# A change to a kernel

A Trainium2 kernel in raw Bass. Each change is traced through the code before it is run; then its result is given, and at the end why.

## The inputs

From the reference program:

~~~python
kernel_name = 'mk_lm_tower_d1_tok_ids768_r4_3e7bb3'
~~~

The reference program's inputs, by name, type and shape:

~~~text
x: int32 [64, 128]
fside_BSS_adj_cooc: float32 [64, 128, 128]
itok_BS_1_30519: int32 [64, 128]
fside_BSS_adj_het: float32 [64, 128, 128]
itok_BS_0_30521: int32 [64, 128]
fside_BSS_adj_isg: float32 [64, 128, 128]
itok_BS_1_30520: int32 [64, 128]
L0_tok_word_emb: float32 [30522, 192]
L0_tok_pos_emb: float32 [128, 192]
L0_tok_W_cooc: float32 [16, 192]
L0_tok_b_cooc: float32 [16]
L0_tok_W_het: float32 [16, 192]
L0_tok_b_het: float32 [16]
L0_tok_W_isg: float32 [16, 192]
L0_tok_b_isg: float32 [16]
L0_tok_W_proj: float32 [192, 240]
L0_tok_b_proj: float32 [192]
L0_tok_ln_gamma: float32 [192]
L0_tok_ln_beta: float32 [192]
L0_attn_w1: float32 [16, 3]
L0_attn_b1: float32 [16]
L0_attn_w2: float32 [16, 16]
L0_attn_b2: float32 [16]
L0_attn_w3: float32 [192, 16]
L0_attn_b3: float32 [192]
L0_attn_freq: float32 [16]
L0_attn_deltas_abs: float32 [192]
L0_attn_bias: float32 [192]
L0_ffn_Wr: float32 [8, 192]
L0_ffn_Wi: float32 [8, 768, 192]
L0_ffn_bi: float32 [8, 768]
L0_ffn_Wo: float32 [8, 192, 768]
L0_ffn_bo: float32 [8, 192]
~~~

## The kernel

This version passes the check below. Parts that the changes do not touch are left out, as marked.

~~~python
from contextlib import ExitStack
import concourse.bass as bass
from concourse import mybir
B, S, D = 64, 128, 192
V = 30522
GRAPHS, GD = 3, 16
E, F = 8, 768
D0 = 128
D1 = D - D0
PG = D1 + GRAPHS * GD
Q = 4
NQ = B // Q
FC = F // 128
WE = 2 * F + FC * D
BLOB = WE + FC + D
XROW = 2 * D + 4
TS = 256
NT = 2 * B * S // TS + E
NC = NT * TS // 128
CC = 8
NCH = D // CC
RING = 4
P8 = 2 * Q
KG = GRAPHS * Q
GRP = 16
W3 = 3
PICKS = 4
NFFT = 2 * S
EPS_TOK, EPS_LN = 1e-12, 1e-5
TWO_PI = 6.283185307179586
C1 = 6.28125
C2 = 0.0019350051879882812
C3 = TWO_PI - C1 - C2
MAGIC = 12582912.0
SPARE = TS
def tower(nc, t, out):
    fp32, bf16, i32, u32 = mybir.dt.float32, mybir.dt.bfloat16, mybir.dt.int32, mybir.dt.uint32
    ALU, ACT, AX = mybir.AluOpType, mybir.ActivationFunctionType, mybir.AxisListType
    ctx = ExitStack()
    with ctx:
        def sb(name, shape, dt=fp32):
            return ctx.enter_context(nc.sbuf_tensor(name, shape, dt))
        def sem(name):
            return ctx.enter_context(nc.semaphore(name))
        def repeat(ap, at, n):
            dims = [list(d) for d in ap.ap]
            dims.insert(at, [0, n])
            return bass.AP(tensor=ap.tensor, offset=ap.offset, ap=dims)
        def reverse(ap):
            dims = [list(d) for d in ap.ap]
            step, n = dims[-1]
            dims[-1] = [-step, n]
            return bass.AP(tensor=ap.tensor, offset=ap.offset + step * (n - 1), ap=dims)
        def after(eng, semaphore, value):
            if not isinstance(value, int) or value > 0:
                eng.wait_ge(semaphore, value)
        def steps(eng, n, body, first=1, last=0):
            for it in range(first):
                body(it)
            with eng.Fori(first, n - last) as it:
                body(it)
            for it in range(n - last, n):
                body(it)
        out_rows = out[0:B * S, :].rearrange("(b s) d -> b s d", s=S)
        kpad_d = nc.dram_tensor("kpad_d", (D, NFFT), fp32).ap()
        xtab_d = nc.dram_tensor("xtab_d", (B * S, XROW // 2), fp32).ap()
        blob_d = nc.dram_tensor("blob_d", (E, 128, BLOB), fp32).ap()
# ... lines 68 to 72 left out
        iota_f = sb("iota_f", [128, 256])
# ... lines 74 to 80 left out
        posb = sb("posb", [128, D])
        gamma = sb("gamma", [128, D])
        beta = sb("beta", [128, D])
        wg = sb("wg", [128, 2, GRAPHS, GRAPHS * GD])
        gbias = sb("gbias", [128, 1])
        wr = sb("wr", [128, 2, E])
        filt = sb("filt", [128, 2, 4])
        small = sb("small", [16, 3 + 16 + 16 + D + 128])
        kT = sb("kT", [128, 2, NFFT])
        emb_g = sb("emb_g", [128, 2, Q, D])
        ev_g = sb("ev_g", [128, 2, GRAPHS, Q, D])
        adj_s = sb("adj_s", [128, 2, GRAPHS, Q, 128])
        grow_s = sb("grow_s", [2 * KG, D])
# ... lines 94 to 102 left out
        stats = sb("stats", [128, GRP, 6])
        mv = sb("mv", [128, GRP, 2])
# ... lines 105 to 107 left out
        ln3 = sb("ln3", [128, 2, B])
        Hs = sb("Hs", [128, B, D])
        U = sb("U", [128, D * B])
        Ut = U[:, :].rearrange("p (c b) -> p c b", b=B)
        wst = sb("wst", [128, WE])
        blob = sb("blob", [128, BLOB])
        xn = U[:, 0:2 * Q * D].rearrange("p (a q d) -> p a q d", a=2, q=Q)
        xrow_f = U[:, 2 * Q * D:2 * Q * D + Q * XROW].rearrange("p (a q x) -> p a q x", a=2, q=Q)
        xrow = U[:, 2 * Q * D:2 * Q * D + Q * XROW].bitcast(bf16).rearrange("p (a q x) -> p a q x", a=2, q=Q)
        old_adj = adj_s[:, :, :, :, :].rearrange("p a j q h -> p (a j q h)")
        xnT0 = old_adj[:, 0:Q * 128]
        xnT1 = old_adj[0:D1, Q * 128:2 * Q * 128]
        lg = sb("lg", [128, Q, E])
        top = sb("top", [128, 2, Q, E])
        topi = sb("topi", [128, Q, E], u32)
        wsm = sb("wsm", [128, 2, 4, Q])
        e01 = sb("e01", [128, 2, B])
        rt = ev_g[:, :, :, :, :].rearrange("p a g q d -> p (a g q d)")
        toep = rt[:, 0:RING * CC * 128].rearrange("p (a c t) -> p a c t", a=RING, c=CC)
        at = [0]
        def carve(n):
            at[0] += n
            assert at[0] <= 2 * GRAPHS * Q * D
            return rt[:, at[0] - n:at[0]]
# ... lines 132 to 136 left out
        cnt = carve(4 * E).rearrange("p (a e) -> p a e", a=4)
# ... lines 138 to 148 left out
        eidf = carve(NT * E).rearrange("p (t e) -> p t e", e=E)
        eidr = carve(NT)
        eid = sb("eid", [1, NT], i32)
# ... lines 152 to 157 left out
        def carve_h(n):
            at_h[0] += n
            assert at_h[0] <= D * B
            return flat[:, at_h[0] - n:at_h[0]]
# ... lines 162 to 171 left out
        bank = [ctx.enter_context(nc.psum_tensor(f"bank{i}", [128, 512], fp32)) for i in range(8)]
# ... lines 173 to 204 left out
        moments_done = sem("moments_done")
# ... lines 206 to 208 left out
        w_out = sem("w_out")
        toep_in = [sem(f"toep_in{s}") for s in range(RING)]
        turned = sem("turned")
        conv = sem("conv")
        conv_read = sem("conv_read")
        ln_done = sem("ln_done")
        hi_done = sem("hi_done")
        lo_done = sem("lo_done")
        xrow_out = [sem(f"xrow_out{p}") for p in range(2)]
        h_out = sem("h_out")
        xn_t = sem("xn_t")
        xnT_ready = sem("xnT_ready")
        logits = sem("logits")
        gap_ready = sem("gap_ready")
        exp_done = sem("exp_done")
        wts_done = sem("wts_done")
        hot_ready = sem("hot_ready")
        ranks = sem("ranks")
        hots_ready = sem("hots_ready")
        pick_used = sem("pick_used")
        table = sem("table")
        ids_done = sem("ids_done")
        wb_in = [sem(f"wb_in{w}") for w in range(W3)]
        stage_done = sem("stage_done")
        xg_in = [sem(f"xg_in{w}") for w in range(W3)]
# ... lines 234 to 243 left out
        N_LOADS = 27
        @block.sync
        def _(sp):
            n = [0]
            def load(dst, src):
                n[0] += 1
                sp.dma_start(dst, src).then_inc(loaded, 16)
            sp.dma_start(ids_i[:, :, :], t["ids"].rearrange("p (j b) -> p j b", j=1 + GRAPHS)).then_inc(ids_in, 16)
            load(cst[:, :], t["cst"])
# ... lines 253 to 273 left out
            def load_adj(i, p):
                for j in range(GRAPHS):
                    sp.dma_start(adj_s[:, p, j, :, :],
                                 t["adj"][j][bass.ds(i * Q, Q), :, :].rearrange("b g h -> g b h")).then_inc(adj_in[p], 16)
            load_adj(0, 0)
            load_adj(1, 1)
# ... lines 280 to 283 left out
            sp.wait_ge(kready, 2)
            sp.dma_start(kpad_d[0:D0, :], kT[:, 0, :]).then_inc(kpad_stored, 16)
            sp.dma_start(kpad_d[D0:D, :], kT[0:D1, 1, :]).then_inc(kpad_stored, 16)
            sp.wait_ge(kpad_stored, 32)
            def load_toep(c, s):
                src = bass.AP(tensor=kpad_d.tensor, offset=c * (CC * NFFT), ap=[[1, 128], [NFFT, CC], [1, 128]])
                sp.dma_start(toep[:, s, :, :], src).then_inc(toep_in[s], 16)
            sp.wait_ge(gvec, NQ)
            for s in range(RING):
                load_toep(s, s)
            with sp.Fori(1, NCH // RING) as it:
                for s in range(RING):
                    sp.wait_ge(turned, it * RING + s + 1 - RING)
                    load_toep(it * RING + s, s)
            def store_rows(i, p):
                sp.dma_start(out_rows[bass.ds(i * Q, Q), :, :].rearrange("b s d -> s b d"),
                             Hs[:, bass.ds(i * Q, Q), :]).then_inc(h_out, 16)
                sp.wait_ge(wts_done, i + 1)
                sp.wait_ge(lo_done, i + 1)
                sp.dma_start(xtab_d[bass.ds(i * (Q * S), Q * S), :].rearrange("(b s) x -> s b x", s=S),
                             xrow_f[:, p, :, :]).then_inc(xrow_out[p], 16)
            sp.wait_ge(cast_done, 1)
            sp.dma_start(out[B * S:B * S + SPARE, :].rearrange("(a p) d -> p a d", a=2),
                         zero_f[:, :, :]).then_inc(h_out, 16)
            sp.wait_ge(conv_read, NCH)
            with sp.Fori(0, NQ // 2) as it:
                for p in range(2):
                    store_rows(2 * it + p, p)
            sp.wait_ge(w_out, 16 * E)
            for p in range(2):
                sp.wait_ge(xrow_out[p], 16 * (NQ // 2))
            sp.wait_ge(ids_done, 1)
            def expert(q):
                return sp.value_load(eid[0:1, bass.ds(q, 1)], min_val=0, max_val=E - 1)
            def load_w(e, w):
                sp.dma_start(wbuf[w], blob_d[bass.ds(e, 1), :, :].rearrange("e p x -> p (e x)")).then_inc(wb_in[w], 16)
            for w in range(W3):
                load_w(expert(w), w)
            with sp.Fori(1, NT // W3) as it:
                for w in range(W3):
# ... lines 324 to 328 left out
                    with sp.Else():
                        sp.sem_inc(wb_in[w], 16)
            sp.wait_ge(h_out, 16 * (NQ + 1))
            for h in range(2):
                sp.wait_ge(scat[h], 16 * NT)
        @block.gpsimd
        def _(pool):
            def gathers(i, p):
                if not (isinstance(i, int) and i < 2):
                    pool.wait_ge(gvec, i - 1)
                nc.gpsimd.tensor_copy(idx[:, p, :].rearrange("p (j b) -> p j b", b=Q), ids_i[:, :, bass.ds(i * Q, Q)]).then_inc(idx_staged, 1)
                pool.wait_ge(idx_staged, i + 1)
                pool.sem_inc(pool_turn, 1)
                for b in range(Q):
                    pool.indirect_dma_start(emb_g[:, p, b, :], None, t["word_emb"],
                                            bass.IndirectOffsetOnAxis(ap=idx[:, p, b:b + 1], axis=0)).then_inc(emb_in[p], 16)
                for j in range(GRAPHS):
                    for b in range(Q):
                        k = (1 + j) * Q + b
                        pool.indirect_dma_start(ev_g[:, p, j, b, :], None, t["word_emb"],
                                                bass.IndirectOffsetOnAxis(ap=idx[:, p, k:k + 1], axis=0)).then_inc(ev_in[p], 16)
            pool.wait_ge(ids_in, 16)
            gathers(0, 0)
            gathers(1, 1)
            with pool.Fori(1, NQ // 2) as it:
                for p in range(2):
                    gathers(2 * it + p, p)
            def low(i, p):
                after(pool, xrow_out[p], 8 * (i - p))
                pool.wait_ge(hi_done, i + 1)
                nc.gpsimd.tensor_tensor(xrow[:, p, :, D:D + D1], xn[:, p, :, D0:D], xrow[:, p, :, D0:D], ALU.subtract)
                nc.gpsimd.tensor_tensor(xrow[:, p, :, D + D1:2 * D], xn[:, p, :, 0:D0], xrow[:, p, :, 0:D0], ALU.subtract).then_inc(lo_done, 1)
            def lows(it):
                for p in range(2):
                    low(2 * it + p, p)
            steps(pool, NQ // 2, lows)
            def fetch(q, w):
                pool.wait_ge(stage_done, q + 1)
                pool.sem_inc(pool_turn, 1)
                for h in range(2):
                    pool.indirect_dma_start(xg_f[:, w, h, :], None, xtab_d,
                                            bass.IndirectOffsetOnAxis(ap=gi[:, w, h:h + 1], axis=0)).then_inc(xg_in[w], 16)
            def add_rows(q, p):
                for h in range(2):
                    after(pool, scat[h], 16 * q)
                pool.wait_ge(yo_ready, q + 1)
                pool.sem_inc(pool_turn, 1)
                for h in range(2):
                    pool.indirect_dma_start(out, bass.IndirectOffsetOnAxis(ap=si[:, p, h:h + 1], axis=0), yo[:, p, h, :], None,
                                            compute_op=ALU.add).then_inc(scat[h], 16)
            for p in range(2):
                pool.wait_ge(xrow_out[p], 16 * (NQ // 2))
            pool.wait_ge(h_out, 16 * (NQ + 1))
            fetch(0, 0)
            fetch(1, 1)
            def tiles(it):
                for w in range(W3):
                    q = W3 * it + w
                    if not (isinstance(q, int) and q + 2 >= NT):
                        fetch(q + 2, (w + 2) % W3)
                    if not (isinstance(q, int) and q < 2):
                        add_rows(q - 2, (w + 1) % W3)
# ... lines 391 to 394 left out
        def _(pe):
            mm = nc.tensor.matmul
            pe.wait_ge(loaded, 16 * N_LOADS)
            z = small[0:3, 35 + D:35 + D + 128]
            mm(bank[0][0:16, 0:128], small[0:3, 0:16], z, start=True, stop=True).then_inc(filt_step, 1)
            nc.tensor.transpose(bank[1][:, 0:128], pos[:, 0:D0], cst[:, 0:128])
            nc.tensor.transpose(bank[1][0:D1, 128:256], pos[:, D0:D], cst[:, 0:128]).then_inc(pos_t, 1)
            pe.wait_ge(pos_ts, 1)
            mm(bank[2][:, 0:D], posT0[:, :], wp0[:, :], start=True, stop=False)
            mm(bank[2][:, 0:D], posT1[:, :], wp1[0:D1, :], start=False, stop=True).then_inc(pos_t, 1)
            pe.wait_ge(filt_in, 1)
            mm(bank[0][0:16, 128:256], small[:, 16:32], sinb[:, 3, :], start=True, stop=True).then_inc(filt_step, 1)
            pe.wait_ge(filt_in, 2)
            mm(bank[0][:, 256:384], small[:, 32:32 + D0], sinb[:, 4, :], start=True, stop=True)
            mm(bank[0][0:D1, 384:512], small[:, 32 + D0:32 + D], sinb[:, 4, :], start=True, stop=True).then_inc(filt_step, 1)
            pe.wait_ge(kready, 2)
            pe.wait_ge(pos_done, 1)
# ... lines 412 to 456 left out
            steps(pe, NQ // 2, pair)
            pe.wait_ge(rows_done, NQ // 2)
            def chunk(it, s):
                c = it * RING + s
                pe.wait_ge(turned, c + 1)
                for k in range(CC):
                    n = 2 if k < CC - 1 else 1
                    last = mm(bank[6 + s % 2][:, k * B:(k + n) * B], tp[:, s % 2, k, :],
                              Ut[:, bass.ds(c * CC + k, n), :].rearrange("p c b -> p (c b)"), start=True, stop=True)
                last.then_inc(conv, 1)
            for s in range(RING):
                if s >= 2:
                    pe.wait_ge(conv_read, s - 1)
                chunk(0, s)
            with pe.Fori(1, NCH // RING) as it:
                for s in range(RING):
                    pe.wait_ge(conv_read, it * RING + s - 1)
                    chunk(it, s)
            def route(it, p):
                i = 2 * it + p
                pe.wait_ge(ln_done, i + 1)
                after(pe, xnT_ready, i)
                for b in range(Q):
                    nc.tensor.transpose(bank[1][:, b * 128:(b + 1) * 128], xn[:, p, b, 0:D0], ident[:, :])
                    last = nc.tensor.transpose(bank[2][0:D1, b * 128:(b + 1) * 128], xn[:, p, b, D0:D], ident[:, :])
                last.then_inc(xn_t, 1)
                pe.wait_ge(xnT_ready, i + 1)
                for b in range(Q):
                    ps = bank[3 + p][:, b * E:(b + 1) * E]
                    mm(ps, xnT0[:, b * 128:(b + 1) * 128], wr[:, 0, :], start=True, stop=False)
                    last = mm(ps, xnT1[:, b * 128:(b + 1) * 128], wr[0:D1, 1, :], start=False, stop=True)
                last.then_inc(logits, 1)
            def routes(it):
                for p in range(2):
                    after(pe, wts_done, 2 * it + p - 1)
                    route(it, p)
            steps(pe, NQ // 2, routes)
            pe.wait_ge(hot_ready, 1)
            hot = ohb[:, :, :].rearrange("p e b -> p (e b)")
            mm(bank[4][:, :], tri[:, :], hot, start=True, stop=True)
            mm(bank[5][:, :], ones_b[:, :], hot, start=True, stop=True).then_inc(ranks, 1)
            mm(bank[6][:, 0:NC], zero_f[:, 0, 0:128], iota_f[:, 0:NC], start=True, stop=False)
            with pe.Fori(0, B // PICKS) as it:
                for a in range(2):
# ... lines 501 to 503 left out
                    last.then_inc(pick_used, 1)
            mm(bank[6][:, 0:NC], zero_f[:, 0, 0:128], iota_f[:, 0:NC], start=False, stop=True).then_inc(table, 1)
            pe.wait_ge(ids_done, 1)
            xT_ps = bank[0][:, :].bitcast(bf16)
            def views(p):
                w = wbuf[p]
                hi = w[:, 0:WE // 2].bitcast(bf16)
                lo = w[:, WE // 2:WE].bitcast(bf16)
                return hi, lo
            def turn_rows(it, w):
                pe.wait_ge(xg_in[w], 32 * (it + 1))
                for h in range(2):
                    for c in range(3):
                        last = nc.tensor.transpose(xT_ps[:, c * TS + h * 128:c * TS + h * 128 + 128],
                                                   xg[:, w, h, c * 128:(c + 1) * 128], identb[:, :])
                last.then_inc(xg_t, 1)
# ... lines 520 to 552 left out
            def tiles(it):
                for w in range(W3):
                    q = W3 * it + w
                    up_tile(it, w)
                    if not (isinstance(q, int) and q + 1 >= NT):
                        turn_rows(it + (w + 1) // W3, (w + 1) % W3)
                    if not (isinstance(q, int) and q == 0):
                        down_tile(q - 1, (w - 1) % W3)
# ... lines 561 to 563 left out
        def _(act):
# ... lines 565 to 576 left out
            def quad(it, p):
                i = 2 * it + p
                act.wait_ge(colsum, i + 1)
                on_diag = bass.AP(tensor=diag, offset=p * KG * (2 * KG + 1), ap=[[4 * KG * KG, 128], [2 * KG + 1, KG]])
                f(on_diag, bank[0][:, p * KG:(p + 1) * KG], ACT.Copy).then_inc(diag_ready, 1)
                act.wait_ge(emb_t, i + 1)
                if p == 0:
                    after(act, proj, it)
                f(xt0[:, p * 512:(p + 1) * 512], bank[1][:, :], ACT.Copy)
                f(xt1[0:D1, p * 512:(p + 1) * 512], bank[2][0:D1, :], ACT.Copy).then_inc(xt_ready, 1)
            def graphs(it):
                act.wait_ge(gvec, 2 * it + 2)
                f(grow_s[:, :], bank[3][0:2 * KG, 0:D], ACT.Copy).then_inc(grow_ready, 1)
                act.wait_ge(gt, it + 1)
                f(gt_s[:, 0, :], bank[0][:, 32:32 + 2 * KG], ACT.Copy)
                f(gt_s[0:D1, 1, :], bank[0][0:D1, 64:64 + 2 * KG], ACT.Copy).then_inc(gt_ready, 1)
                act.wait_ge(gfeat, it + 1)
                f(xt1[D1:PG, :].rearrange("p (b s) -> p b s", b=P8), repeat(bank[3][D1:PG, 256:256 + P8], 2, 128), ACT.Relu,
                  bias=gbias[D1:PG, :]).then_inc(gfeat_ready, 1)
            def normal(it):
                act.wait_ge(ln_ready, it + 1)
                for b in range(P8):
                    last = f(Ut[:, :, bass.ds(it * P8 + b, 1)].rearrange("p c b -> p (c b)"),
                             Hs[:, bass.ds(it * P8 + b, 1), :].rearrange("p b d -> p (b d)"), ACT.Identity,
                             scale=ln2[:, 0, b:b + 1], bias=ln2[:, 1, b:b + 1])
                last.then_inc(rows_done, 1)
            def load_expert(e):
                act.dma_start(wst[:, :], t["wsrc"][bass.ds(e, 1), :, :].rearrange("e p x -> p (e x)")).then_inc(w_in, 16)
                act.dma_start(blob[:, WE:WE + FC], t["bi"][bass.ds(e, 1), :, :].rearrange("e p x -> p (e x)")).then_inc(w_in, 16)
                act.dma_start(blob[:, WE + FC:BLOB],
                              t["bo"][bass.ds(e, 1), :, :].rearrange("e o x -> o (e x)").to_broadcast([128, D])).then_inc(w_in, 16)
            def split_hi(e):
                act.wait_ge(w_in, 48 * (e + 1))
                f(blob[:, 0:WE // 2].bitcast(bf16), wst[:, :], ACT.Copy).then_inc(w_hi, 1)
            def store_expert(e):
                act.wait_ge(w_lo, e + 1)
                act.dma_start(blob_d[bass.ds(e, 1), :, :].rearrange("e p x -> p (e x)"), blob[:, :]).then_inc(w_out, 16)
            def pairs(it):
                first = isinstance(it, int)
                quad(it, 0)
                if not first:
                    split_hi(it - 1)
                quad(it, 1)
                graphs(it)
                if not first:
                    store_expert(it - 1)
                    normal(it - 1)
                    act.wait_ge(w_out, 16 * it)
                load_expert(it)
            steps(act, NQ // 2, pairs)
            normal(NQ // 2 - 1)
            split_hi(E - 1)
            store_expert(E - 1)
            act.wait_ge(w_out, 16 * E)
            def turn(it):
                for s in range(RING):
                    c = it * RING + s
                    act.wait_ge(toep_in[s], 16 * (it + 1))
                    after(act, conv, c - 1)
                    f(tp[:, s % 2, :, :], reverse(toep[:, s, :, :]), ACT.Copy).then_inc(turned, 1)
            steps(act, NCH // RING, turn)
            def row_parts(i, p):
                after(act, xn_t, i - 1)
                after(act, lo_done, i - 1)
                for b in range(Q):
                    last = f(xn[:, p, b, :], Hs[:, bass.ds(i * Q + b, 1), :].rearrange("p b d -> p (b d)"), ACT.Identity,
                             scale=ln3[:, 0, bass.ds(i * Q + b, 1)], bias=ln3[:, 1, bass.ds(i * Q + b, 1)])
                last.then_inc(ln_done, 1)
                after(act, xrow_out[p], 8 * (i - p))
                act.wait_ge(ln_done, i + 1)
                f(xrow[:, p, :, 0:D], xn[:, p, :, :], ACT.Copy).then_inc(hi_done, 1)
            def turned_parts(i, p):
                act.wait_ge(xn_t, i + 1)
                after(act, logits, i)
                f(xnT0[:, :], bank[1][:, :], ACT.Copy)
                f(xnT1[:, :], bank[2][0:D1, :], ACT.Copy).then_inc(xnT_ready, 1)
            def gap_exp(i, p):
                act.wait_ge(gap_ready, i + 1)
                f(wsm[:, p, 1, :], wsm[:, p, 0, :], ACT.Exp).then_inc(exp_done, 1)
            def quads4(g):
                act.wait_ge(moments_done, g + 1)
                for k in range(4):
                    i = 4 * g + k
                    row_parts(i, k % 2)
                    turned_parts(i, k % 2)
                    if not (isinstance(i, int) and i == 0):
                        gap_exp(i - 1, (k + 1) % 2)
            steps(act, NQ // 4, quads4)
            gap_exp(NQ - 1, 1)
            act.wait_ge(h_out, 16 * (NQ + 1))
            def hidden(q, w):
                bi = wbuf[w][:, WE:WE + FC]
                for c in range(0, FC, 2):
                    act.wait_ge(up, FC // 2 * q + c // 2 + 1)
                    for d in (c, c + 1):
                        ps = bank[2 + c // 2][:, (d % 2) * TS:(d % 2 + 1) * TS]
                        f(hh[w][:, d, :], ps, ACT.Gelu, bias=bi[:, d:d + 1])
                        last = f(hf[w][:, d, :], ps, ACT.Gelu, bias=bi[:, d:d + 1])
                    last.then_inc(gelu, 1)
            def tiles(it):
                for w in range(W3):
                    q = W3 * it + w
                    after(act, down, q - W3 + 1)
                    hidden(q, w)
            steps(act, NT // W3, tiles)
        @block.vector
        def _(dve):
            v = nc.vector
            fence = dve.drain
            dve.wait_ge(loaded, 16 * N_LOADS)
            v.tensor_copy(ident[:, :], cst[:, 0:128])
            v.tensor_copy(identb[:, :], cst[:, 0:128])
# ... lines 689 to 702 left out
            for n in range(2):
# ... lines 704 to 717 left out
                fence()
                v.tensor_scalar(sinb[:, 2, :], sinb[:, 2, :], 3.1415925, -3.1415925, ALU.min, ALU.max).then_inc(filt_arg, 1)
            dve.wait_ge(filt_step, 3)
            dve.wait_ge(dec_done, 1)
            for c, n in ((0, D0), (1, D1)):
                kk = kT[0:n, c, 0:S]
# ... lines 724 to 726 left out
                fence()
                v.tensor_tensor(kT[0:n, c, S - 1:S], kT[0:n, c, S - 1:S], filt[0:n, c, 2:3], ALU.add).then_inc(kready, 1)
            dve.wait_ge(pos_t, 2)
            v.tensor_tensor(posb[:, :], bank[2][:, 0:D], bproj[:, :], ALU.add).then_inc(pos_done, 1)
            def rsqrt(n, out_ap, eps):
                y, t, x = rs[:, 0, 0:n], rs[:, 1, 0:n], rs[:, 2, 0:n]
                v.tensor_scalar(x, mv[:, 0:n, 1], eps, None, ALU.add)
                fence()
                v.tensor_scalar(y.bitcast(i32), x.bitcast(i32), 1, None, ALU.logical_shift_right)
                v.tensor_scalar(x, x, -0.5, None, ALU.mult)
                fence()
                v.tensor_scalar(y.bitcast(i32), y.bitcast(i32), -1.0, float(0x5F3759DF), ALU.mult, ALU.add)
                for step in range(3):
                    fence()
                    v.tensor_tensor(t, y, y, ALU.mult)
                    fence()
                    v.tensor_tensor(t, t, x, ALU.mult)
                    fence()
                    v.scalar_tensor_tensor(out_ap if step == 2 else y, t, 1.5, y, ALU.add, ALU.mult)
                fence()
            def moments(n, src):
                for b in range(n):
                    v.bn_stats(stats[:, b, :], src(b))
                fence()
                for b in range(n):
                    v.bn_aggr(mv[:, b, :], stats[:, b, :])
                fence()
            def rows(it):
                dve.wait_ge(proj, it + 1)
                for h in range(P8 // 2):
                    last = v.tensor_tensor(ys[:, 2 * h:2 * h + 2, :], bank[4 + h][:, 0:2 * D].rearrange("p (b d) -> p b d", b=2),
                                           repeat(posb[:, :], 1, 2), ALU.add)
                last.then_inc(proj_read, 1)
                fence()
                moments(P8, lambda b: ys[:, b, :])
                rsqrt(P8, ln1[:, :], EPS_TOK)
                h = lambda b: Hs[:, bass.ds(it * P8 + b, 1), :].rearrange("p b d -> p (b d)")
                for b in range(P8):
                    v.scalar_tensor_tensor(ys[:, b, :], ys[:, b, :], mv[:, b, 0:1], gamma[:, :], ALU.subtract, ALU.mult)
                fence()
                for b in range(P8):
                    v.scalar_tensor_tensor(h(b), ys[:, b, :], ln1[:, b:b + 1], beta[:, :], ALU.mult, ALU.add)
                fence()
                moments(P8, h)
                after(dve, rows_done, it)
                rsqrt(P8, ln2[:, 0, :], EPS_LN)
                v.scalar_tensor_tensor(ln2[:, 1, :], mv[:, 0:P8, 0], -1.0, ln2[:, 0, :], ALU.mult, ALU.mult).then_inc(ln_ready, 1)
                fence()
            def split_lo(e):
                dve.wait_ge(w_hi, e + 1)
                v.tensor_tensor(blob[:, WE // 2:WE].bitcast(bf16), wst[:, :], blob[:, 0:WE // 2].bitcast(bf16), ALU.subtract).then_inc(w_lo, 1)
            def pairs(it):
                rows(it)
                split_lo(it)
            steps(dve, NQ // 2, pairs)
            def add_conv(it, s):
                c = it * RING + s
                dve.wait_ge(conv, c + 1)
                h = Hs[:, :, bass.ds(c * CC, CC)]
                v.tensor_tensor(h, h, bank[6 + s % 2][:, :].rearrange("p (c b) -> p b c", b=B), ALU.add).then_inc(conv_read, 1)
            fence()
            with dve.Fori(0, NCH // RING) as it:
                for s in range(RING):
                    add_conv(it, s)
            fence()
            def group_moments(g):
                moments(GRP, lambda b: Hs[:, bass.ds(g * GRP + b, 1), :].rearrange("p b d -> p (b d)"))
                at_g = bass.ds(g * GRP, GRP)
                rsqrt(GRP, ln3[:, 0, at_g], EPS_LN)
                v.scalar_tensor_tensor(ln3[:, 1, at_g], mv[:, :, 0], -1.0, ln3[:, 0, at_g], ALU.mult, ALU.mult).then_inc(moments_done, 1)
                fence()
            def choices(i, p):
                dve.wait_ge(logits, i + 1)
                v.tensor_copy(lg[:, :, :], bank[3 + p][:, 0:Q * E].rearrange("p (b e) -> p b e", b=Q))
                fence()
                for b in range(Q):
                    v.max(top[:, p, b, :], lg[:, b, :])
                fence()
                v.tensor_tensor(wsm[:, p, 0, :], top[:, p, :, 1], top[:, p, :, 0], ALU.subtract).then_inc(gap_ready, 1)
                for b in range(Q):
                    v.max_index(topi[:, b, :], top[:, p, b, :], lg[:, b, :])
                fence()
                for k in range(2):
                    v.tensor_copy(e01[:, k, bass.ds(i * Q, Q)], topi[:, :, k])
            def shares(i, p):
                dve.wait_ge(exp_done, i + 1)
                v.tensor_scalar(wsm[:, p, 2, :], wsm[:, p, 1, :], 1.0, None, ALU.add)
                fence()
                v.reciprocal(wsm[:, p, 3, :], wsm[:, p, 2, :])
                fence()
                after(dve, xrow_out[p], 8 * (i - p))
                v.tensor_copy(xrow_f[:, p, :, D], wsm[:, p, 3, :])
                v.scalar_tensor_tensor(xrow_f[:, p, :, D + 1], wsm[:, p, 1, :], 1.0, wsm[:, p, 3, :], ALU.subtract, ALU.mult).then_inc(wts_done, 1)
            group_moments(0)
            def groups(g):
                if not (isinstance(g, int) and g == NQ // 4 - 1):
                    group_moments(g + 1)
                for k in range(4):
                    i = 4 * g + k
                    choices(i, k % 2)
                    if not (isinstance(i, int) and i == 0):
                        shares(i - 1, (k + 1) % 2)
            steps(dve, NQ // 4, groups, last=1)
            shares(NQ - 1, 1)
            fence()
            iota_e = bass.AP(tensor=iota_f, offset=0, ap=[[256, 128], [1, E], [0, B]])
            for k in range(2):
                v.tensor_tensor(oh[k], iota_e, repeat(e01[:, k, :], 1, E), ALU.is_equal)
            v.memset(onesf, 1.0)
            fence()
            v.tensor_tensor(ohb[:, :, :], oh[0], oh[1], ALU.add).then_inc(hot_ready, 1)
            dve.wait_ge(ranks, 1)
            tot = bank[5][:, :].rearrange("p (e b) -> p e b", e=E)
            for e in range(E):
# ... lines 841 to 848 left out
            v.tensor_scalar(cnti[:, 1, :], cnti[:, 0, :], 8, None, ALU.logical_shift_right)
            fence()
            v.tensor_copy(cnt[:, 1, :], cnti[:, 1, :])
            fence()
            v.tensor_tensor_scan(cnt[:, 2, :], onesf[:, 0:E], cnt[:, 1, :], 0.0, ALU.mult, ALU.add)
            fence()
            v.tensor_tensor(cnt[:, 3, :], cnt[:, 2, :], cnt[:, 1, :], ALU.subtract)
            v.tensor_tensor(sl, run, tot, ALU.subtract)
            fence()
            v.tensor_tensor(sl, sl, bank[4][:, :].rearrange("p (e b) -> p e b", e=E), ALU.add)
            v.tensor_scalar(cnt[:, 3, :], cnt[:, 3, :], float(TS), None, ALU.mult)
            fence()
            v.tensor_tensor(sl, sl, repeat(cnt[:, 3, :], 2, B), ALU.add)
# ... lines 862 to 877 left out
            def hots(it):
                for a in range(2):
                    n = 2 * it + a
                    after(dve, pick_used, n - 1)
                    rows_of = slp[:, bass.ds(n * (PICKS // 2), PICKS // 2), :].rearrange("p b k -> p (b k)")
                    v.tensor_tensor(hot_p[:, a, :, :], repeat(iota_f[:, 0:128], 1, PICKS),
                                    rows_of.unsqueeze(2).to_broadcast([128, PICKS, 128]), ALU.is_equal)
                    for r in range(PICKS):
                        b, k = bass.ds(n * (PICKS // 2) + r // 2, 1), r % 2
                        last = v.tensor_scalar(hot_q[:, a, r, :], iota_f[:, 0:NC], slq[:, b, k], row_v[:, b, k], ALU.is_equal, ALU.mult)
                    last.then_inc(hots_ready, 1)
            steps(dve, B // PICKS, hots)
            dve.wait_ge(table, 1)
            v.tensor_scalar(row_o, bank[6][:, 0:NC], 0.5, None, ALU.is_lt)
            v.tensor_scalar(row_k[:, :], bank[6][:, 0:NC], B * S + 0.5, None, ALU.is_gt)
            v.tensor_scalar(id_f, bank[6][:, 0:NC], 1.0, None, ALU.subtract)
            fence()
            v.scalar_tensor_tensor(id_f, row_k[:, :], -float(B * S), id_f, ALU.mult, ALU.add)
            fence()
            v.tensor_scalar(id_g[:, :], id_f, 0.0, None, ALU.max)
            v.tensor_tensor(row_o, row_o, cst[:, 641:641 + NC], ALU.mult)
            fence()
            v.tensor_tensor(id_s[:, :], id_f, row_o, ALU.add)
            iota_t = bass.AP(tensor=iota_f, offset=0, ap=[[256, 128], [1, NT], [0, E]])
            v.tensor_tensor(eidf, iota_t, repeat(cnt[:, 2, :], 1, NT), ALU.is_ge)
            fence()
            v.tensor_reduce(eidr, eidf, AX.X, ALU.add)
            fence()
            v.tensor_scalar(eid[:, :], eidr[0:1, :], float(E - 1), None, ALU.min)
            fence()
            dve.sem_inc(ids_done, 1)
            def stage_tile(q, w):
                v.tensor_copy(gi[:, w, :], id_g[:, bass.ds(2 * q, 2)]).then_inc(stage_done, 1)
            def transposed(q, w):
                dve.wait_ge(xg_t, q + 1)
                v.tensor_copy(xgT[:, w, :, :], bank[0][:, :].bitcast(bf16)[:, 0:3 * TS].rearrange("p (c n) -> p c n", c=3)).then_inc(xgT_ready, 1)
            def weights(q, w):
                for h in range(2):
                    v.scalar_tensor_tensor(wk[:, w, h:h + 1], xg_f[:, w, h, D + 1:D + 2], row_k[:, bass.ds(2 * q + h, 1)],
                                           xg_f[:, w, h, D:D + 1], ALU.mult, ALU.add)
            def split_hidden(q, w, blocks):
                for c in blocks:
                    dve.wait_ge(gelu, FC // 2 * q + c // 2 + 1)
                    last = v.tensor_tensor(hl[w][:, c:c + 2, :], hf[w][:, c:c + 2, :], hh[w][:, c:c + 2, :], ALU.subtract)
                return last
            def bias_out(q, w):
                for h in range(2):
                    after(dve, scat[h], 16 * (q - W3 + 1))
                dve.wait_ge(down, q + 1)
                v.tensor_copy(si[:, w, :], id_s[:, bass.ds(2 * q, 2)])
                v.tensor_tensor(yo[:, w, :, :], bank[5 + w][:, 0:2 * D].rearrange("p (h d) -> p h d", h=2),
                                repeat(wbuf[w][:, WE + FC:BLOB], 1, 2), ALU.add).then_inc(biased, 1)
                fence()
                for h in range(2):
                    last = v.tensor_scalar(yo[:, w, h, :], yo[:, w, h, :], wk[:, w, h:h + 1], None, ALU.mult)
                last.then_inc(yo_ready, 1)
            dve.wait_ge(h_out, 16 * (NQ + 1))
            stage_tile(0, 0)
            stage_tile(1, 1)
            transposed(0, 0)
            def tiles(it):
                for w in range(W3):
                    q = W3 * it + w
                    weights(q, w)
                    if not (isinstance(q, int) and q + 2 >= NT):
                        stage_tile(q + 2, (w + 2) % W3)
                    after(dve, down, q - W3 + 1)
                    split_hidden(q, w, (0, 2))
                    if not (isinstance(q, int) and q + 1 >= NT):
                        transposed(q + 1, (w + 1) % W3)
                    split_hidden(q, w, (4,)).then_inc(hid, 1)
                    if not (isinstance(q, int) and q == 0):
                        bias_out(q - 1, (w - 1) % W3)
            steps(dve, NT // W3, tiles, last=1)
            bias_out(NT - 1, (NT - 1) % W3)
def kernel(**inputs):
# ... lines 954 to 957 left out
    L = "L0_tok_"
# ... lines 959 to 962 left out
    cst = np.concatenate([np.eye(128, dtype=np.float32), (r[:, None] < r[None, :]).astype(np.float32),
                          np.tile(np.arange(256, dtype=np.float32), (128, 1)), np.tile(t[::-1], (128, 1)), r[:, None],
# ... lines 965 to 989 left out
    for name, x in arrays.items():
        feeds[f"in_{name}"] = np.ascontiguousarray(x)
        handles[name] = nc.dram_tensor(f"in_{name}", x.shape, mybir.dt.from_np(x.dtype), kind="ExternalInput").ap()
    handles["adj"] = [handles[f"adj{j}"] for j in range(GRAPHS)]
    out = nc.dram_tensor("out_0", (B * S + SPARE, D), mybir.dt.float32, kind="ExternalOutput").ap()
# ... lines 995 to 998 left out
~~~

## The check

Each version is built for the chip and then run in the instruction-level simulator with its race detector on. The run must end, and the outputs must be finite and agree with the reference within bounds. A version can fail by a data race, a semaphore race, a deadlock, NaN or inf, wrong values, a read of memory that it has not written, or a refusal by the build. The simulator fills memory that was never written with NaN and refuses most reads of bytes that still belong to an earlier tile.

## Change 1, to the kernel above

~~~diff
--- before.py
+++ after.py
@@ -22,7 +22,8 @@
 RING = 4
 P8 = 2 * Q
 KG = GRAPHS * Q
-GRP = 16
+GRP = 4 * Q
+XR = 4
 W3 = 3
 PICKS = 4
 NFFT = 2 * S
@@ -84,6 +85,7 @@
         wg = sb("wg", [128, 2, GRAPHS, GRAPHS * GD])
         gbias = sb("gbias", [128, 1])
         wr = sb("wr", [128, 2, E])
+        junk = sb("junk", [128, 1])
         filt = sb("filt", [128, 2, 4])
         small = sb("small", [16, 3 + 16 + 16 + D + 128])
         kT = sb("kT", [128, 2, NFFT])
@@ -112,11 +114,12 @@
         wst = sb("wst", [128, WE])
         blob = sb("blob", [128, BLOB])
         xn = U[:, 0:2 * Q * D].rearrange("p (a q d) -> p a q d", a=2, q=Q)
-        xrow_f = U[:, 2 * Q * D:2 * Q * D + Q * XROW].rearrange("p (a q x) -> p a q x", a=2, q=Q)
-        xrow = U[:, 2 * Q * D:2 * Q * D + Q * XROW].bitcast(bf16).rearrange("p (a q x) -> p a q x", a=2, q=Q)
+        xrows = U[:, 2 * Q * D:2 * Q * D + XR * Q * XROW // 2]
+        xrow_f = xrows.rearrange("p (a q x) -> p a q x", a=XR, q=Q)
+        xrow = xrows.bitcast(bf16).rearrange("p (a q x) -> p a q x", a=XR, q=Q)
         old_adj = adj_s[:, :, :, :, :].rearrange("p a j q h -> p (a j q h)")
-        xnT0 = old_adj[:, 0:Q * 128]
-        xnT1 = old_adj[0:D1, Q * 128:2 * Q * 128]
+        xnT0 = old_adj[:, 0:2 * Q * 128].rearrange("p (a n) -> p a n", a=2)
+        xnT1 = old_adj[0:D1, 2 * Q * 128:4 * Q * 128].rearrange("p (a n) -> p a n", a=2)
         lg = sb("lg", [128, Q, E])
         top = sb("top", [128, 2, Q, E])
         topi = sb("topi", [128, Q, E], u32)
@@ -214,7 +217,7 @@
         ln_done = sem("ln_done")
         hi_done = sem("hi_done")
         lo_done = sem("lo_done")
-        xrow_out = [sem(f"xrow_out{p}") for p in range(2)]
+        xrow_out = [sem(f"xrow_out{p}") for p in range(XR)]
         h_out = sem("h_out")
         xn_t = sem("xn_t")
         xnT_ready = sem("xnT_ready")
@@ -224,6 +227,7 @@
         wts_done = sem("wts_done")
         hot_ready = sem("hot_ready")
         ranks = sem("ranks")
+        eid_done = sem("eid_done")
         hots_ready = sem("hots_ready")
         pick_used = sem("pick_used")
         table = sem("table")
@@ -306,13 +310,13 @@
             sp.dma_start(out[B * S:B * S + SPARE, :].rearrange("(a p) d -> p a d", a=2),
                          zero_f[:, :, :]).then_inc(h_out, 16)
             sp.wait_ge(conv_read, NCH)
-            with sp.Fori(0, NQ // 2) as it:
-                for p in range(2):
-                    store_rows(2 * it + p, p)
+            with sp.Fori(0, NQ // XR) as it:
+                for p in range(XR):
+                    store_rows(XR * it + p, p)
             sp.wait_ge(w_out, 16 * E)
-            for p in range(2):
-                sp.wait_ge(xrow_out[p], 16 * (NQ // 2))
-            sp.wait_ge(ids_done, 1)
+            for p in range(XR):
+                sp.wait_ge(xrow_out[p], 16 * (NQ // XR))
+            sp.wait_ge(eid_done, 1)
             def expert(q):
                 return sp.value_load(eid[0:1, bass.ds(q, 1)], min_val=0, max_val=E - 1)
             def load_w(e, w):
@@ -353,15 +357,16 @@
             with pool.Fori(1, NQ // 2) as it:
                 for p in range(2):
                     gathers(2 * it + p, p)
-            def low(i, p):
-                after(pool, xrow_out[p], 8 * (i - p))
-                pool.wait_ge(hi_done, i + 1)
-                nc.gpsimd.tensor_tensor(xrow[:, p, :, D:D + D1], xn[:, p, :, D0:D], xrow[:, p, :, D0:D], ALU.subtract)
-                nc.gpsimd.tensor_tensor(xrow[:, p, :, D + D1:2 * D], xn[:, p, :, 0:D0], xrow[:, p, :, 0:D0], ALU.subtract).then_inc(lo_done, 1)
-            def lows(it):
-                for p in range(2):
-                    low(2 * it + p, p)
-            steps(pool, NQ // 2, lows)
+            def low(g, s):
+                p = s % 2
+                after(pool, xrow_out[s], 16 * g)
+                pool.wait_ge(hi_done, XR * g + s + 1)
+                nc.gpsimd.tensor_tensor(xrow[:, s, :, D:D + D1], xn[:, p, :, D0:D], xrow[:, s, :, D0:D], ALU.subtract)
+                nc.gpsimd.tensor_tensor(xrow[:, s, :, D + D1:2 * D], xn[:, p, :, 0:D0], xrow[:, s, :, 0:D0], ALU.subtract).then_inc(lo_done, 1)
+            def lows(g):
+                for s in range(XR):
+                    low(g, s)
+            steps(pool, NQ // XR, lows)
             def fetch(q, w):
                 pool.wait_ge(stage_done, q + 1)
                 pool.sem_inc(pool_turn, 1)
@@ -376,11 +381,12 @@
                 for h in range(2):
                     pool.indirect_dma_start(out, bass.IndirectOffsetOnAxis(ap=si[:, p, h:h + 1], axis=0), yo[:, p, h, :], None,
                                             compute_op=ALU.add).then_inc(scat[h], 16)
-            for p in range(2):
-                pool.wait_ge(xrow_out[p], 16 * (NQ // 2))
-            pool.wait_ge(h_out, 16 * (NQ + 1))
+            for p in range(XR):
+                pool.wait_ge(xrow_out[p], 16 * (NQ // XR))
+            pool.wait_ge(w_out, 16 * E)
             fetch(0, 0)
             fetch(1, 1)
+            pool.wait_ge(h_out, 16 * (NQ + 1))
             def tiles(it):
                 for w in range(W3):
                     q = W3 * it + w
@@ -472,25 +478,29 @@
                 for s in range(RING):
                     pe.wait_ge(conv_read, it * RING + s - 1)
                     chunk(it, s)
-            def route(it, p):
-                i = 2 * it + p
+            def turn_quad(i, p):
                 pe.wait_ge(ln_done, i + 1)
                 after(pe, xnT_ready, i)
                 for b in range(Q):
                     nc.tensor.transpose(bank[1][:, b * 128:(b + 1) * 128], xn[:, p, b, 0:D0], ident[:, :])
                     last = nc.tensor.transpose(bank[2][0:D1, b * 128:(b + 1) * 128], xn[:, p, b, D0:D], ident[:, :])
                 last.then_inc(xn_t, 1)
+            def score(i, p):
                 pe.wait_ge(xnT_ready, i + 1)
+                after(pe, gap_ready, i - 1)
                 for b in range(Q):
                     ps = bank[3 + p][:, b * E:(b + 1) * E]
-                    mm(ps, xnT0[:, b * 128:(b + 1) * 128], wr[:, 0, :], start=True, stop=False)
-                    last = mm(ps, xnT1[:, b * 128:(b + 1) * 128], wr[0:D1, 1, :], start=False, stop=True)
+                    mm(ps, xnT0[:, p, b * 128:(b + 1) * 128], wr[:, 0, :], start=True, stop=False)
+                    last = mm(ps, xnT1[:, p, b * 128:(b + 1) * 128], wr[0:D1, 1, :], start=False, stop=True)
                 last.then_inc(logits, 1)
+            turn_quad(0, 0)
             def routes(it):
                 for p in range(2):
-                    after(pe, wts_done, 2 * it + p - 1)
-                    route(it, p)
-            steps(pe, NQ // 2, routes)
+                    i = 2 * it + p
+                    if not (isinstance(i, int) and i == NQ - 1):
+                        turn_quad(i + 1, 1 - p)
+                    score(i, p)
+            steps(pe, NQ // 2, routes, last=1)
             pe.wait_ge(hot_ready, 1)
             hot = ohb[:, :, :].rearrange("p e b -> p (e b)")
             mm(bank[4][:, :], tri[:, :], hot, start=True, stop=True)
@@ -624,10 +634,9 @@
                     act.wait_ge(w_out, 16 * it)
                 load_expert(it)
             steps(act, NQ // 2, pairs)
+            split_hi(E - 1)
             normal(NQ // 2 - 1)
-            split_hi(E - 1)
             store_expert(E - 1)
-            act.wait_ge(w_out, 16 * E)
             def turn(it):
                 for s in range(RING):
                     c = it * RING + s
@@ -635,34 +644,43 @@
                     after(act, conv, c - 1)
                     f(tp[:, s % 2, :, :], reverse(toep[:, s, :, :]), ACT.Copy).then_inc(turned, 1)
             steps(act, NCH // RING, turn)
-            def row_parts(i, p):
+            def row_parts(g, s):
+                i, p = XR * g + s, s % 2
                 after(act, xn_t, i - 1)
                 after(act, lo_done, i - 1)
                 for b in range(Q):
                     last = f(xn[:, p, b, :], Hs[:, bass.ds(i * Q + b, 1), :].rearrange("p b d -> p (b d)"), ACT.Identity,
                              scale=ln3[:, 0, bass.ds(i * Q + b, 1)], bias=ln3[:, 1, bass.ds(i * Q + b, 1)])
                 last.then_inc(ln_done, 1)
-                after(act, xrow_out[p], 8 * (i - p))
+                after(act, xrow_out[s], 16 * g)
                 act.wait_ge(ln_done, i + 1)
-                f(xrow[:, p, :, 0:D], xn[:, p, :, :], ACT.Copy).then_inc(hi_done, 1)
+                f(xrow[:, s, :, 0:D], xn[:, p, :, :], ACT.Copy).then_inc(hi_done, 1)
             def turned_parts(i, p):
                 act.wait_ge(xn_t, i + 1)
-                after(act, logits, i)
-                f(xnT0[:, :], bank[1][:, :], ACT.Copy)
-                f(xnT1[:, :], bank[2][0:D1, :], ACT.Copy).then_inc(xnT_ready, 1)
+                after(act, logits, i - 1)
+                f(xnT0[:, p, :], bank[1][:, :], ACT.Copy)
+                f(xnT1[:, p, :], bank[2][0:D1, :], ACT.Copy).then_inc(xnT_ready, 1)
             def gap_exp(i, p):
                 act.wait_ge(gap_ready, i + 1)
                 f(wsm[:, p, 1, :], wsm[:, p, 0, :], ACT.Exp).then_inc(exp_done, 1)
-            def quads4(g):
-                act.wait_ge(moments_done, g + 1)
-                for k in range(4):
-                    i = 4 * g + k
-                    row_parts(i, k % 2)
-                    turned_parts(i, k % 2)
+            act.wait_ge(moments_done, 1)
+            row_parts(0, 0)
+            act.wait_ge(moments_done, 2)
+            def groups(g):
+                for s in range(XR):
+                    i = XR * g + s
+                    if not (isinstance(i, int) and i == NQ - 1):
+                        if s == XR - 1:
+                            act.wait_ge(moments_done, g + 3)
+                            row_parts(g + 1, 0)
+                        else:
+                            row_parts(g, s + 1)
+                    turned_parts(i, s % 2)
                     if not (isinstance(i, int) and i == 0):
-                        gap_exp(i - 1, (k + 1) % 2)
-            steps(act, NQ // 4, quads4)
+                        gap_exp(i - 1, (s + 1) % 2)
+            steps(act, NQ // XR, groups, last=1)
             gap_exp(NQ - 1, 1)
+            f(junk[:, :], gbias[:, :], ACT.Gelu)
             act.wait_ge(h_out, 16 * (NQ + 1))
             def hidden(q, w):
                 bi = wbuf[w][:, WE:WE + FC]
@@ -744,13 +762,15 @@
                     fence()
                     v.scalar_tensor_tensor(out_ap if step == 2 else y, t, 1.5, y, ALU.add, ALU.mult)
                 fence()
+            def aggregate(n):
+                fence()
+                for b in range(n):
+                    v.bn_aggr(mv[:, b, :], stats[:, b, :])
+                fence()
             def moments(n, src):
                 for b in range(n):
                     v.bn_stats(stats[:, b, :], src(b))
-                fence()
-                for b in range(n):
-                    v.bn_aggr(mv[:, b, :], stats[:, b, :])
-                fence()
+                aggregate(n)
             def rows(it):
                 dve.wait_ge(proj, it + 1)
                 for h in range(P8 // 2):
@@ -789,11 +809,14 @@
                 for s in range(RING):
                     add_conv(it, s)
             fence()
-            def group_moments(g):
-                moments(GRP, lambda b: Hs[:, bass.ds(g * GRP + b, 1), :].rearrange("p b d -> p (b d)"))
-                at_g = bass.ds(g * GRP, GRP)
-                rsqrt(GRP, ln3[:, 0, at_g], EPS_LN)
-                v.scalar_tensor_tensor(ln3[:, 1, at_g], mv[:, :, 0], -1.0, ln3[:, 0, at_g], ALU.mult, ALU.mult).then_inc(moments_done, 1)
+            def row_stats(first, places):
+                for b in places:
+                    v.bn_stats(stats[:, b, :], Hs[:, bass.ds(first + b, 1), :].rearrange("p b d -> p (b d)"))
+            def scales(first, n):
+                aggregate(n)
+                at_g = bass.ds(first, n)
+                rsqrt(n, ln3[:, 0, at_g], EPS_LN)
+                v.scalar_tensor_tensor(ln3[:, 1, at_g], mv[:, 0:n, 0], -1.0, ln3[:, 0, at_g], ALU.mult, ALU.mult).then_inc(moments_done, 1)
                 fence()
             def choices(i, p):
                 dve.wait_ge(logits, i + 1)
@@ -808,26 +831,35 @@
                 fence()
                 for k in range(2):
                     v.tensor_copy(e01[:, k, bass.ds(i * Q, Q)], topi[:, :, k])
-            def shares(i, p):
-                dve.wait_ge(exp_done, i + 1)
+            def shares(g, s):
+                p = s % 2
+                dve.wait_ge(exp_done, XR * g + s + 1)
                 v.tensor_scalar(wsm[:, p, 2, :], wsm[:, p, 1, :], 1.0, None, ALU.add)
                 fence()
                 v.reciprocal(wsm[:, p, 3, :], wsm[:, p, 2, :])
                 fence()
-                after(dve, xrow_out[p], 8 * (i - p))
-                v.tensor_copy(xrow_f[:, p, :, D], wsm[:, p, 3, :])
-                v.scalar_tensor_tensor(xrow_f[:, p, :, D + 1], wsm[:, p, 1, :], 1.0, wsm[:, p, 3, :], ALU.subtract, ALU.mult).then_inc(wts_done, 1)
-            group_moments(0)
+                after(dve, xrow_out[s], 16 * g)
+                v.tensor_copy(xrow_f[:, s, :, D], wsm[:, p, 3, :])
+                v.scalar_tensor_tensor(xrow_f[:, s, :, D + 1], wsm[:, p, 1, :], 1.0, wsm[:, p, 3, :], ALU.subtract, ALU.mult).then_inc(wts_done, 1)
+            row_stats(0, range(Q))
+            scales(0, Q)
+            row_stats(Q, range(GRP - Q))
+            scales(Q, GRP - Q)
+            parts = [range(0, 5), range(5, 10), range(10, GRP)]
             def groups(g):
-                if not (isinstance(g, int) and g == NQ // 4 - 1):
-                    group_moments(g + 1)
-                for k in range(4):
-                    i = 4 * g + k
-                    choices(i, k % 2)
-                    if not (isinstance(i, int) and i == 0):
-                        shares(i - 1, (k + 1) % 2)
-            steps(dve, NQ // 4, groups, last=1)
-            shares(NQ - 1, 1)
+                for s in range(XR):
+                    i = XR * g + s
+                    choices(i, s % 2)
+                    if s > 0:
+                        shares(g, s - 1)
+                    elif not isinstance(g, int) or g > 0:
+                        shares(g - 1, XR - 1)
+                    if s < 3 and not (isinstance(g, int) and g == NQ // XR - 1):
+                        row_stats((g + 1) * GRP, parts[s])
+                        if s == 2:
+                            scales((g + 1) * GRP, GRP)
+            steps(dve, NQ // XR, groups, last=1)
+            shares(NQ // XR - 1, XR - 1)
             fence()
             iota_e = bass.AP(tensor=iota_f, offset=0, ap=[[256, 128], [1, E], [0, B]])
             for k in range(2):
@@ -852,6 +884,12 @@
             fence()
             v.tensor_tensor_scan(cnt[:, 2, :], onesf[:, 0:E], cnt[:, 1, :], 0.0, ALU.mult, ALU.add)
             fence()
+            iota_t = bass.AP(tensor=iota_f, offset=0, ap=[[256, 128], [1, NT], [0, E]])
+            v.tensor_tensor(eidf, iota_t, repeat(cnt[:, 2, :], 1, NT), ALU.is_ge)
+            fence()
+            v.tensor_reduce(eidr, eidf, AX.X, ALU.add)
+            fence()
+            v.tensor_scalar(eid[:, :], eidr[0:1, :], float(E - 1), None, ALU.min).then_inc(eid_done, 1)
             v.tensor_tensor(cnt[:, 3, :], cnt[:, 2, :], cnt[:, 1, :], ALU.subtract)
             v.tensor_tensor(sl, run, tot, ALU.subtract)
             fence()
@@ -898,12 +936,6 @@
             v.tensor_tensor(row_o, row_o, cst[:, 641:641 + NC], ALU.mult)
             fence()
             v.tensor_tensor(id_s[:, :], id_f, row_o, ALU.add)
-            iota_t = bass.AP(tensor=iota_f, offset=0, ap=[[256, 128], [1, NT], [0, E]])
-            v.tensor_tensor(eidf, iota_t, repeat(cnt[:, 2, :], 1, NT), ALU.is_ge)
-            fence()
-            v.tensor_reduce(eidr, eidf, AX.X, ALU.add)
-            fence()
-            v.tensor_scalar(eid[:, :], eidr[0:1, :], float(E - 1), None, ALU.min)
             fence()
             dve.sem_inc(ids_done, 1)
             def stage_tile(q, w):
~~~

### Trace

**Step 1. Hunks in order.**
- Constants: `GRP = 4 * Q` is still 16, and `XR = 4` is new.
- `junk`, a new [128, 1] SBUF tensor.
- `xrows`: four xrow slots in `U`. `xnT0`/`xnT1` get two slots each in `old_adj`.
- `xrow_out` becomes four semaphores, and `eid_done` is new.
- SP: row stores run in four slots, and the weight loads wait for `eid_done` instead of `ids_done`.
- GpSimd: `low(g, s)`, new final waits, and `h_out` now waited after two fetches.
- PE: `route` splits into `turn_quad` and `score`, with one quad of lookahead.
- ACT: `split_hi(E - 1)` before `normal`; the `w_out` wait removed; `row_parts` one quad ahead; a Gelu into `junk`.
- DVE: `aggregate`, `row_stats`, `scales`, `shares(g, s)`; the `eid` computation moved up.

**Step 2. Sizes.** `U` has 192·64 = 12288 floats. `xn` takes 2·4·192 = 1536. `xrows` takes 4·4·388/2 = 3104 and ends at 4640. As bf16 that is 6208 = 4·4·388, so both rearranges divide. `old_adj` has 2·3·4·128 = 3072 columns and the new views end at 2048. `xnT0[:, p, :]` is 512 wide, like `bank[1]`. SBUF grows by the one small `junk`. Other aliases of `old_adj` past 1024, if any, are in left-out lines.

**Step 3. Does any xn or xrow slot get overwritten early?** With i = 4g+s, `row_parts` writes xn slot s%2, last used by quad i-2. It waits `xn_t >= i-1` and `lo_done >= i-1`, so quads 0..i-2 have been transposed and subtracted. The hi copy of quad i-2 is on ACT itself, and `low` of that quad waited for its `hi_done` before raising `lo_done`. For xrow slot s, `after(act, xrow_out[s], 16 * g)` means g completed stores of that slot: quad 4 (g=1, s=0) needs 16, which is quad 0's store; quad 15 needs `xrow_out[3]` at 48. `low` and `shares` use the same counts. The final wait is 16·(16/4) = 64 per slot, matching four stores. Each slot has one store in flight, so its count is unambiguous.

**Step 4. PE and the banks.** `turn_quad(i)` waits `ln_done >= i+1` and `xnT_ready >= i`, so banks 1 and 2 have been read for quad i-1 before being rewritten. `score(i)` writes `bank[3 + p]`, last read by `choices(i-2)`. `gap_ready >= i-1` covers quads 0..i-2, and that increment comes after the fenced `tensor_copy` from the bank. `turned_parts(i)` overwrites xnT slot p after `logits >= i-1`, so `score(i-2)` is finished. The bank and slot reuse is covered.

With `last=1`, PE trip it=7 has an int i: i=14 turns quad 15, and i=15 skips. Quad 0 is turned before the loop. That makes sixteen turns and sixteen scores.

**Step 5. Can the lookahead lock up?** In trip i ACT runs `row_parts(i+1)`, which needs `xn_t >= i`; turn i-1 is PE trip i-2. It then runs `turned_parts(i)`, needing turn i from PE trip i-1, which itself needs only `xnT_ready >= i`. Then `gap_exp(i-1)` needs `choices(i-1)`, hence `score(i-1)`, which needs `xnT_ready >= i` and `gap_ready >= i-2`. All of these are earlier work.

The slot wait in `row_parts(i+1)` needs the store of quad i-3, hence `shares(i-3)`, which follows `choices(i-2)`. ACT has already served both. No cycle appears.

**Step 6. moments_done.** `scales(0, 4)` gives 1, `scales(4, 12)` gives 2, and group g adds one at s=2. ACT waits `g + 3` at s=3: g=0 needs 3, g=2 needs 5. DVE stops after g=2 with exactly 5. ACT's int g=3 has i=15 at s=3 and skips. DVE reaches that `scales` after `choices(4g+2)` and `shares(4g+1)`, whose `exp_done` of 4g+2 comes from ACT trip 4g+2, before its wait.

**Step 7. DVE statistics.** First come rows 0..3 in places 0..3, then rows 4..15 in places 0..11, with fences in `aggregate` and at the end of `scales`. Later groups fill 0..4, 5..9 and 10..15, then aggregate all 16. `mv[:, 0:n, 0]` matches `ln3` at `bass.ds(first, n)`. `shares(g - 1, 3)` waits `exp_done` 4g and uses p=1, and the last call waits 16. `wsm` slot p is rewritten by `choices(i)` only after `shares(i-2)` in program order.

**Step 8. The moved eid.** `cnt[:, 2, :]` comes from the scan, followed by a fence. `eidf` and `eidr` are each fenced from their readers. `eid_done` is attached to the `eid` write itself, so SP's `value_load` follows its completion. `cnt[:, 3, :]` is not read by it.

Does the earlier `load_w` overlap the id computation's memory? `wbuf` is defined in left-out lines. Three blobs are 8658 floats. SP waits all `xrow_out` first, which fits a place in `U`. The printed lines show nothing of the hot phase in `U`, so no conflict is shown.

**Step 9. GpSimd's h_out.** Could `fetch(0, 0)` write bytes that row stores still read? `fetch` waits `stage_done >= q+1`, and DVE raises that only after its own `dve.wait_ge(h_out, 16 * (NQ + 1))`. The accumulating DMAs come in `add_rows`, after GpSimd's own `h_out` wait. xtab rows are covered by the four `xrow_out` waits. This ordering holds.

**Step 10. The removed ACT w_out wait.** It stood between the last blob store and `turn`. SP keeps `w_out` before reading `blob_d`, and GpSimd gains it before `fetch`. ACT's next write is `tp`, whose storage is left out. If it lay in `wst`, `store_expert` has already waited `w_lo`; if in `blob`, the store would be unordered. No printed line puts it there. `split_hi(E - 1)` before `normal` is safe: blob's previous store was awaited by `act.wait_ge(w_out, 16 * it)` at it=7.

**Step 11. junk.** `f(junk[:, :], gbias[:, :], ACT.Gelu)` reads all 128 partitions, while the printed earlier use is `gbias[D1:PG, :]`, partitions 64..111. Whether the load fills all 128 is in left-out lines. A partial load would make this a read of unwritten bytes. `junk` is read by nothing, and the operand is legal for ScalarE.

**Step 12. Weighing.** The counts, slots and banks close on printed lines. The riskiest new access in the pipeline is the lookahead write of banks 1 and 2, closed by `after(pe, xnT_ready, i)`. Remaining doubts rest on unseen lines: the extent of the `gbias` load first, then where `tp` and `wbuf` lie. Nothing printed makes a fault, so the forecast is a pass, with an unwritten read as the likeliest alternative.

Verdict before the run: it passes the check (chance of passing: 73 in 100).

### Result

The version read memory that it had not written, or went out of bounds.

~~~text
RuntimeError: Attempt to read data for sbuf tensor gbias (id: 23) accessed memory that's partially uninitialized
~~~

## Trying a fix

Step 11 found this fault. The message names `gbias`, partially uninitialized: `f(junk[:, :], gbias[:, :], ACT.Gelu)` reads 128 partitions, while the printed use takes `gbias[D1:PG, :]`, 64 to 111. The load likely fills only those. A repair has to read those rows alone.

~~~diff
--- before.py
+++ after.py
@@ -681,5 +681,5 @@
             steps(act, NQ // XR, groups, last=1)
             gap_exp(NQ - 1, 1)
-            f(junk[:, :], gbias[:, :], ACT.Gelu)
+            f(junk[D1:PG, :], gbias[D1:PG, :], ACT.Gelu)
             act.wait_ge(h_out, 16 * (NQ + 1))
             def hidden(q, w):
~~~

The early Gelu now reads only partitions 64 to 111, which `graphs` already reads as its bias, so they are written. It still issues one Gelu before the `h_out` wait, and `junk` has no reader. No count or size changes. The remaining risk is a second fault behind the first, in the storage of `tp` or `wbuf` after the removed `w_out` wait, or in the later tiles, none of which this run need have reached. Chance of passing: 84 in 100.

The patched version passed the check.

The pass confirms that `gbias[D1:PG, :]` is written and that the full-height read was the fault; the patched version was not run on a chip. That the load fills only those rows was a guess at left-out lines. "None of which this run need have reached" is wrong for `tp`: ACT runs `turn` before the early Gelu, so the failing run had already written `tp`; only the `wbuf` loads and the later tiles may still have lain ahead. The patch cures the fault, adds no order and keeps the early Gelu. "A repair has to read those rows alone" is too strong: `ln3[:, 0, 0:1]`, which `scales` writes on all 128 partitions, would also serve as input.

## Why change 1 failed

The deciding rule, that a version can fail by a read of memory that it has not written, comes from the check. Before the change the slice in `graphs` protected the lines: its bias operand took 48 of the 128 partitions.

On a chip nothing printed reads `junk`; the line presumably only brings the Gelu table in early. ScalarE lanes would take whatever bytes lie there, into an unused result, so the code points to the checker alone objecting (not run).

The trace in hindsight. Step 11 found the right line, left the extent of the load open, and step 12 forecast a pass. The printed code leaned the other way: the feature bias has `GRAPHS * GD` = 48 values, and its sole printed use before the change is sliced to exactly that many partitions, so no printed line needs the other 80. Step 12 did name an unwritten read as the likeliest alternative; a new read wider than the earlier printed use, under a check that can fail a version for a read of memory that it has not written, deserved more weight than that.

Step 10 says blob's previous store was awaited by `act.wait_ge(w_out, 16 * it)` at it=7; that holds, since 112 covers experts 0 to 6. Its remark on `tp` stayed open. Step 5 says that turn i needs "only `xnT_ready >= i`", which leaves out `pe.wait_ge(ln_done, i + 1)`; `row_parts` for quad i raises that one ACT trip earlier (quad 0's before the loop), so the finding of no cycle stands. The patched version also lacks that `w_out` wait, keeps the lookahead and the moved `eid`, and passes, so in the simulator none of them is a second fault.

To carry over. When a change adds a dummy instruction, such as a table warm-up, that reads an existing tile whole, compare its partitions with those the tile's other uses slice: a tile used only on `D1:PG` may be written only there.
